# A change to a kernel

A Trainium2 kernel in raw Bass. Each change is traced through the code before it is run; then its result is given, and at the end why.

## The inputs

From the reference program:

~~~python
kernel_name = 'mk_conv_attn_hybrid_d2_conv_nchw256_r4_ddac19'
~~~

The reference program's inputs, by name, type and shape:

~~~text
x: float32 [4, 64, 56, 56]
L0_conv_w1c: float32 [32, 64]
L0_conv_b1c: float32 [32]
L0_conv_w2c: float32 [32, 64]
L0_conv_b2c: float32 [32]
L0_conv_w3c: float32 [64, 64]
L0_conv_b3c: float32 [64]
L0_conv_bn1_g: float32 [32]
L0_conv_bn1_b: float32 [32]
L0_conv_bn1_m: float32 [32]
L0_conv_bn1_v: float32 [32]
L0_conv_cw1: float32 [32, 32]
L0_conv_bn2_g: float32 [32]
L0_conv_bn2_b: float32 [32]
L0_conv_bn2_m: float32 [32]
L0_conv_bn2_v: float32 [32]
L0_conv_cw2: float32 [8, 32]
L0_conv_cw2_b: float32 [8]
L1_attn_att_w: float32 [192]
L1_attn_z_w: float32 [64, 128]
L1_attn_z_b: float32 [64]
L1_attn_r_w: float32 [64, 128]
L1_attn_r_b: float32 [64]
L1_attn_f_w: float32 [64, 128]
L1_attn_f_b: float32 [64]
L1_ffn_Wg: float32 [64, 8]
L1_ffn_bg: float32 [8]
L1_ffn_W1: float32 [8, 64, 256]
L1_ffn_b1: float32 [8, 256]
L1_ffn_W2: float32 [8, 256, 64]
L1_ffn_b2: float32 [8, 64]
~~~

## The kernel

This version passes the check below. Parts that the changes do not touch are left out, as marked.

~~~python
from contextlib import ExitStack
import numpy as np
import concourse.bass as bass
from concourse import mybir
F32 = mybir.dt.float32
F16 = mybir.dt.float16
ALU = mybir.AluOpType
ACT = mybir.ActivationFunctionType
AX = mybir.AxisListType
B, C, H, W = 4, 64, 56, 56
PIX = H * W
PAIRS = B // 2
# ... lines 13 to 15 left out
NH, SP = 8, 8
NQ = 4
ROWS = 8
CH = ROWS * W
NCH = H // ROWS
STEPS = 2 * K
# ... lines 22 to 25 left out
BANK = 512
# ... lines 27 to 30 left out
    at, out = 0, {}
# ... lines 32 to 42 left out
def conv_prepare(nc, x, consts, tok_c, cst, tok, x1, x2p, x3st, x3_dram, x3_sent):
    with ExitStack() as ctx:
        def sb(name, shape, dt=F32):
            return ctx.enter_context(nc.sbuf_tensor(name, shape, dt))
        def sem(name):
            return ctx.enter_context(nc.semaphore(name))
# ... lines 49 to 77 left out
        def vec(name):
            a = CONV_COLS["vec"][0] + VEC[name]
            return cst[:, a:a + 1]
        def mat(name, i=0, n=128):
            a = CONV_COLS[name][0] + i * n
            return cst[:, a:a + n]
        with nc.Block() as block:
# ... lines 85 to 104 left out
            def _(v):
                n = [0]
                def link(ins):
                    n[0] += 1
                    ins.then_inc(dve, 1)
                    v.wait_ge(dve, n[0])
# ... lines 111 to 114 left out
                v.tensor_scalar(bnv[:, 1:2], vec("v2"), EPS, None, ALU.add).then_inc(var_ready, 1)
# ... lines 116 to 124 left out
                v.tensor_scalar(cwt[:, :], mat("cw1"), tmp[:, 1:2], None, ALU.mult).then_inc(bn_ready, 1)
                v.wait_ge(cw_turned, 1)
                v.tensor_copy(mat("cw1"), psx[:, 1, 0, 0:128]).then_inc(cw_copied, 1)
# ... lines 128 to 143 left out
                for t in range(PAIRS):
                    v.tensor_scalar(xn[:, t, :], xin[:, t, :], gm[:, t, 0:1], rstd[:, t:t + 1],
                                    ALU.subtract, ALU.mult).then_inc(xn_ready, 1)
# ... lines 147 to 161 left out
            def _(act):
# ... lines 163 to 165 left out
                for k in range(NCH):
# ... lines 167 to 173 left out
                    for s in range(2):
                        x3v = x3st[:, s, 0:PADDED].rearrange("p (r c) -> p r c", c=WP)
                        act.activation(x3v[:, rows, PAD:PAD + W],
                                       ps[:, 2 + s, :].rearrange("p (r c) -> p r c", c=W), ACT.Identity,
                                       bias=vec("b3b" if s else "b3a")).then_inc(evac_done, 1)
            @block.tensor
            def _(pe):
                pe.wait_ge(c_in, 16)
                pe.wait_ge(bn_ready, 1)
                pe.transpose(psx[:, 1, 0, 0:128], cwt[:, :], mat("ident")).then_inc(cw_turned, 1)
# ... lines 184 to 186 left out
                for k in range(NCH):
# ... lines 188 to 191 left out
                    for o, name, i in ((0, "w1", 0), (1, "w2", 0), (2, "w3", 0), (3, "w3", PAIRS)):
                        for t in range(PAIRS):
                            if k == 0 and o == 0:
                                pe.wait_ge(xn_ready, t + 1)
                            part = slice(64 * t, 64 * t + 64)
# ... lines 197 to 200 left out
def conv_main(nc, x, cst, front, win, x3_dram, x3_sent, conv_out, tres_in, last_in, early_added):
    with ExitStack() as ctx:
        def sb(name, shape, dt=F32):
            return ctx.enter_context(nc.sbuf_tensor(name, shape, dt))
        def psum(name, shape):
            return ctx.enter_context(nc.psum_tensor(name, shape, F32))
        def sem(name):
            return ctx.enter_context(nc.semaphore(name))
# ... lines 209 to 233 left out
        top_done = sem("cm_top_done")
# ... lines 235 to 250 left out
        LAST = STEPS - 1
# ... lines 252 to 254 left out
        def mat(name, n=128):
            a = CONV_COLS[name][0]
            return cst[:, a:a + n]
        def vec(name):
            a = CONV_COLS["vec"][0] + VEC[name]
            return cst[:, a:a + 1]
# ... lines 261 to 268 left out
        with nc.Block() as block:
# ... lines 270 to 302 left out
            def _(pool):
                def sub(s):
# ... lines 305 to 311 left out
                    pool.tensor_tensor(diff[:, s % ND, 0:n, :].rearrange("p n (r c) -> p n r c", c=W),
                                       a.rearrange("p n (r c) -> p n r c", c=W), b, ALU.subtract).then_inc(sub_done, 1)
                def shift(s):
                    c, k = divmod(s, STEPS)
                    if k == 0:
                        pool.wait_ge(top_done, 2 * c + 2)
                    pool.tensor_tensor(lg[:, s % RING, :], lg[:, s % RING, :], topb[:, :],
                                       ALU.subtract).then_inc(shift_done, 1)
# ... lines 320 to 330 left out
            def _(v):
# ... lines 332 to 343 left out
                def across(c, turn):
# ... lines 345 to 347 left out
                    v.tensor_tensor(topb[:, :] if turn else top[:, c % 2, :], ps_lg[:, 0:CH], top[:, c % 2, :],
                                    ALU.max).then_inc(top_done, 1)
                def product(s, hs):
# ... lines 351 to 361 left out
                    v.tensor_tensor(prod[:, hs, :, 0:CH].rearrange("p s (r c) -> p s r c", c=W),
                                    ev.rearrange("p s (r c) -> p s r c", c=W), wv, ALU.mult).then_inc(prod_done, 1)
                v.memset(hid[96:128, 1, :, :], 0.0).then_inc(lanes_done, 1)
                v.memset(rden_d[:, :, :], 0.0).then_inc(lanes_done, 1)
                for T in TURNS:
                    c = chunk_at(T, MUL_D)
                    if c is not None:
                        v.wait_ge(wide_out, c + 1)
                        v.tensor_tensor(cout[:, :, :], cout[:, :, :],
                                        rden[:, :].unsqueeze(1).broadcast_to([128, 2, CH]),
                                        ALU.mult).then_inc(out_done, 1)
# ... lines 373 to 387 left out
            def _(act):
# ... lines 389 to 392 left out
                def hidden(s):
# ... lines 394 to 397 left out
                    act.activation(hid[0:n, s % 2, :, :], ps_hid[0:n, :, 0:CH], ACT.Relu,
                                   bias=vec("t2")[0:n]).then_inc(hrelu_done, 1)
# ... lines 400 to 420 left out
                def place(c):
# ... lines 422 to 426 left out
                    for q in range(NQ):
                        part = slice(32 * q, 32 * q + 32)
# ... lines 429 to 455 left out
            def _(pe):
# ... lines 457 to 468 left out
                def logits(s):
# ... lines 470 to 473 left out
                    if k < 2 and c >= 1:
                        pe.wait_ge(top_done, 2 * (c - 1) + k + 1)
# ... lines 476 to 481 left out
                def rotate(c, turn):
                    pe.wait_ge(run_done, min(N, (c + 1) * STEPS + turn))
                    if turn == 1:
                        pe.wait_ge(top_done, 2 * c + 1)
# ... lines 486 to 521 left out
TT = 128
NT = -(-PIX // TT)
LAST = PIX - (NT - 1) * TT
GROUP = 4
NG = -(-NT // GROUP)
E, HID = 8, 256
# ... lines 528 to 534 stand in the diff
    ("w1", E * HID), ("w2", HT * C), ("b1", HT), ("b2", EP), ("wg", 2 * E), ("bg", 2 * E), ("rank", 2 * E),
    ("spread", 2 * EP * 128)])
TVEC = {n: i for i, n in enumerate(["keep", "one", "wa", "wb", "wc", "bz", "br", "bf"])}
def tokens_of_front(front):
    return front[:, 0:PAIRS * PIX].rearrange("p (t n) -> p t n", t=PAIRS)
def second_window(win):
    return win[:, 1, :, :].rearrange("p s n -> p (s n)")[:, 0:PAIRS * PIX].rearrange("p (t n) -> p t n", t=PAIRS)
def columns_of(k):
    return slice(k * CH, (k + 1) * CH) if isinstance(k, int) else bass.ds(k * CH, CH)
def tile_tokens(n):
    return TT if n < NT - 1 else LAST
def group_tiles(g):
    return range(GROUP * g, min(NT, GROUP * (g + 1)))
def attention(nc, tok, tres, xa, xhat, xT, xs, vh, vl, wa, attn, early_added, last_in, t1_dram, in_t, rden_dram):
    with ExitStack() as ctx:
        def sb(name, shape, dt=F32):
            return ctx.enter_context(nc.sbuf_tensor(name, shape, dt))
        def psum(name, shape):
# ... lines 553 to 561 stand in the diff
        DP, DN = 16, CH // 16
# ... lines 563 to 572 stand in the diff
        den = sb("at_den", [DP, DN])
        var = sb("at_var", [128, PAIRS, 2 * NT])
        rstd = sb("at_rstd", [128, PAIRS, 2 * NT])
        mhalf = sb("at_mhalf", [128, 2 * NT])
        flat = attn[:, :, :].rearrange("p b n -> p (b n)")
        sq = flat[:, 0:NT * 128].rearrange("p (n c) -> p n c", c=128)
        hi = [attn[:, B - PAIRS + t, :].bitcast(F16)[:, 0:PIX] for t in range(PAIRS)]
        lo = [attn[:, B - PAIRS + t, :].bitcast(F16)[:, PIX:2 * PIX] for t in range(PAIRS)]
        stage = flat[:, 0:2 * CH].rearrange("p (a n) -> p a n", a=2)
        moved_half = flat[:, 2 * CH:4 * CH].rearrange("p (a n) -> p a n", a=2)
        ps_s = psum("at_ps_s", [128, 2, 2, BANK])
        ps_m = psum("at_ps_m", [128, RB, BANK])
        ps_a = psum("at_ps_a", [128, BANK])
# ... lines 586 to 591 stand in the diff
        turned_out = sem("at_turned_out")
        squared = sem("at_squared")
        var_done = sem("at_var_done")
        mhalf_set = sem("at_mhalf_set")
# ... lines 596 to 603 left out
        spread = [sem(f"at_spread{b}") for b in range(B)]
        v_done = sem("at_v_done")
        vh_done = sem("at_vh_done")
        vl_done = sem("at_vl_done")
        rough_done = sem("at_rough_done")
        rough_max = sem("at_rough_max")
        top_done = sem("at_top_done")
        top_turned = sem("at_top_turned")
        top_half = sem("at_top_half")
        top_in = sem("at_top_in")
# ... lines 614 to 626 left out
        def mat(name, i=0, n=128):
            a = TOK_COLS[name][0] + i * n
            return tok[:, a:a + n]
        def vec(name):
            a = TOK_COLS["tvec"][0] + TVEC[name]
            return tok[:, a:a + 1]
        def tiles(s):
            return range(2 * s, min(NT, 2 * s + 2))
        def prob_of(s):
            return prob_last[:, :].unsqueeze(1) if s == SL - 1 else prob[:, s % NP, :, :]
# ... lines 637 to 649 stand in the diff
            return ps_m[:, g % 2, :] if t == 0 else ps_s[:, 0, g % 2, :]
        def back_bank(t, g):
            if t == 0:
                return ps_a if g % 2 else ps_m[:, RB - 1, :]
            return ps_s[:, 1, g % 2, :]
        def sum_rows(m):
            return slice(64, 128) if m % 2 == 0 else slice(0, 64)
# ... lines 657 to 663 left out
        with nc.Block() as block:
            @block.sync
            def _(sp):
# ... lines 667 to 670 left out
                def stack(t):
                    sp.wait_ge(stored[t], 16)
                    sp.wait_ge(split, NG + t)
                    for i in range(2):
                        part = slice(64 * i, 64 * i + 64)
                        sp.dma_start(xs[0:64, 2 * t + i, :], hi[t][part, :]).then_inc(spread[2 * t + i], 16)
# ... lines 677 to 684 stand in the diff
                        sp.dma_start(halves[:, a, :],
                                     stage[64 * a + C - 1:64 * a + C, n % 2, :]
                                     .rearrange("p (a n) -> p a n", n=DN)).then_inc(gathered, 16)
                    sp.dma_start(moved_half[sum_rows(m), n % 2, :],
# ... lines 689 to 694 left out
                    sp.dma_start(rden[:, :], rden_dram.broadcast_to([128, CH])).then_inc(rden_in, 16)
                stack(0)
                for i in range(B * NCH):
                    if i >= 2:
                        denominators(*divmod(i - 2, NCH), i - 2)
                    maxima(*divmod(i, NCH))
                    if i == 0:
                        stack(1)
                    if i == (B - 1) * NCH:
                        sp.wait_ge(score_done, 2 * NCH * SL)
# ... lines 705 to 711 stand in the diff
                pool.memset(mhalf[:, :], -0.5).then_inc(mhalf_set, 1)
                pool.wait_ge(mhalf_set, 1)
                for t in range(PAIRS):
                    for g in range(NG):
                        w = group_rows(g)
                        rows = slice(2 * GROUP * g, min(2 * NT, 2 * GROUP * (g + 1)))
# ... lines 718 to 720 left out
                def finish(m, k, n, par):
                    at = attn[sum_rows(m), 2 * (m // 2) + 1, columns_of(k)]
# ... lines 723 to 728 left out
                    pool.tensor_tensor(at, at, rden[sum_rows(m), :], ALU.mult).then_inc(divided, 1)
# ... lines 730 to 734 left out
            def _(pe):
                def turn(t, g):
# ... lines 737 to 742 left out
                    for n in group_tiles(g):
                        w = tile_tokens(n)
                        ins = pe.matmul(turn_bank(t, g)[0:w, (n % GROUP) * 128:(n % GROUP) * 128 + 128],
                                        tres[:, t, n * TT:n * TT + w], mat("centre"), start=True, stop=True)
                    ins.then_inc(turned, 1)
                def turn_back(t, g):
# ... lines 749 to 752 left out
                        pe.wait_ge(back_out, t * NG + g - 1)
                    for n in group_tiles(g):
                        w = tile_tokens(n)
                        ins = pe.transpose(back_bank(t, g)[:, (n % GROUP) * TT:(n % GROUP) * TT + w],
# ... lines 757 to 776 stand in the diff
                        pe.wait_ge(exp_done, n * SL + s - 1)
                    t = tiles(s)[a]
                    w = tile_tokens(t)
                    for h, half in enumerate((vh, vl)):
                        ins = pe.matmul(ps_s[0:w, (s + par) % 2, a, 0:CH], xs[:, m, t * TT:t * TT + w],
                                        half[:, m, columns_of(k)], start=(h == 0), stop=(h == 1))
                    if a == len(tiles(s)) - 1:
                        ins.then_inc(score_done, 1)
                def sums(m, n, s, a):
# ... lines 786 to 793 left out
                    ins = pe.matmul(ps_a[64 * a:64 * a + 64, 0:CH], xT[:, m // 2, t, 64 * i:64 * i + 64],
                                    prob_of(s)[:, a, :], start=(t < 2), stop=(t >= NT - 2), tile_position=(0, 64 * a))
                    if a == len(tiles(s)) - 1:
                        ins.then_inc(sum_done, 1)
# ... lines 798 to 803 stand in the diff
                        turn_back(0, g - 2)
                pe.wait_ge(ready, 1)
                pe.wait_ge(back_out, NG)
                for k in range(NCH):
                    if k >= 4:
# ... lines 809 to 825 stand in the diff
                                    sums(m, i - 1, back, a)
                        elif attend and s == 1 and step != (0, 1):
                            for back in range(SL - LAG, SL):
# ... lines 829 to 842 stand in the diff
                            if s < NG:
                                turn(1, s)
                            if 0 <= s - BACK_AFTER < NG:
# ... lines 846 to 855 stand in the diff
                    for a in range(len(tiles(s))):
                        sums(B - 1, B * NCH - 1, s, a)
            @block.scalar
            def _(act):
                def query_half(b, k, u, bank):
# ... lines 861 to 867 stand in the diff
                    for s in range(SL):
                        if step != (0, 0):
                            n = i - 1
                            act.wait_ge(score_done, n * SL + s + 1)
                            if s == SL - 1 and step != (0, 1):
                                act.wait_ge(sum_done, n * SL)
                            elif NP <= s < SL - 1:
                                act.wait_ge(sum_done, n * SL + s - NP + 1)
                            elif s < NP and step != (0, 1):
                                act.wait_ge(sum_done, n * SL + s - NP)
                            a = len(tiles(s))
                            w = tile_tokens(tiles(s)[-1])
                            act.activation(prob_of(s)[0:w, 0:a, :], ps_s[0:w, (s + 1 - par) % 2, 0:a, 0:CH],
                                           ACT.Exp).then_inc(exp_done, 1)
                        else:
                            if s < NG:
                                turn_out(1, s)
                            if 0 <= s - BACK_AFTER < NG:
                                turn_back_out(1, s - BACK_AFTER)
                        if s == PROJECT_AT and b < B - 1:
                            query_half(b + 1, q, i + NCH, ps_m[:, PROJECT_BANK, 0:CH])
                    if step == (0, 0):
                        first_half(1)
# ... lines 891 to 901 left out
                def turn_back_out(t, g):
                    at = group_columns(g)
                    bank = back_bank(t, g)[:, 0:at.stop - at.start]
                    act.wait_ge(back, t * NG + g + 1)
                    act.copy(xhat[:, t, at], bank).then_inc(back_out, 1)
                    if t == 0:
                        act.activation(hi[t][:, at], bank, ACT.Identity, bias=vec("one"),
                                       scale=vec("keep")).then_inc(hi_done, 1)
                def first_half(t):
                    act.wait_ge(back_out, (t + 1) * NG)
                    act.activation(hi[t], xhat[:, t, :], ACT.Identity, bias=vec("one"),
                                   scale=vec("keep")).then_inc(hi_done, 1)
# ... lines 914 to 923 left out
            def _(v):
                n = [0]
                def link(ins):
                    n[0] += 1
                    ins.then_inc(chain, 1)
                    v.wait_ge(chain, n[0])
                def query_rest(b, k, u, bank):
                    v.wait_ge(vh_done, u + 1)
                    v.scalar_tensor_tensor(out=vl[:, b, columns_of(k)], in0=bank, scalar=vbias[:, :],
                                           in1=vh[:, b, columns_of(k)], op0=ALU.add,
                                           op1=ALU.subtract).then_inc(vl_done, 1)
# ... lines 935 to 943 left out
                def variance(t, g):
                    w = group_rows(g)
                    v.wait_ge(turned_out, t * NG + g + 1)
                    link(v.tensor_reduce(var[0:w, t, rows(g)], by_row(sq, g), AX.X, ALU.add))
                    v.tensor_scalar(var[0:w, t, rows(g)], var[0:w, t, rows(g)], 1.0 / C, EPS, ALU.mult,
                                    ALU.add).then_inc(var_done, 1)
                def normalize(t, g):
                    at = by_row(xT[:, t, :, :], g)
                    v.wait_ge(rstd_done, t * NG + g + 1)
                    v.tensor_tensor(at, at, rstd[0:group_rows(g), t, rows(g)].unsqueeze(2).broadcast_to(list(at.shape)),
                                    ALU.mult).then_inc(normed, 1)
                def lower(g):
                    at = group_columns(g)
                    v.wait_ge(hi_done, g + 1)
                    v.scalar_tensor_tensor(out=lo[0][:, at], in0=back_bank(0, g)[:, 0:at.stop - at.start],
                                           scalar=vec("keep"), in1=hi[0][:, at], op0=ALU.mult,
                                           op1=ALU.subtract).then_inc(split, 1)
                def second_half(t):
# ... lines 962 to 967 stand in the diff
                        v.memset(xT[:, t, 0:NT - 1, c], 1.0)
                        ins = v.memset(xT[0:LAST, t, NT - 1:NT, c], 1.0)
                    return ins
# ... lines 971 to 986 stand in the diff
                for t in range(PAIRS):
                    add(t)
                for g in range(NG + 3):
                    if g < NG:
                        variance(0, g)
                    if 1 <= g <= NG:
# ... lines 993 to 998 stand in the diff
                def block_out(n, par):
                    v.wait_ge(sum_done, n * SL + SL)
                    v.wait_ge(divided, n + 1)
                    v.tensor_copy(stage[:, par, :], ps_a[:, 0:CH]).then_inc(sums_out, 1)
                def invert(n):
                    v.wait_ge(gathered, (n + 1) * 32)
# ... lines 1005 to 1037 stand in the diff
                last = B * NCH - 1
                block_out(last, last % 2)
                invert(last)
def gates_and_experts(nc, tok, ffn_c, wa, xhat, xT, attn, tres, in_t, t1_dram, out):
    with ExitStack() as ctx:
        def sb(name, shape, dt=F32):
            return ctx.enter_context(nc.sbuf_tensor(name, shape, dt))
        def sem(name):
            return ctx.enter_context(nc.semaphore(name))
        R = NT * 2
# ... lines 1048 to 1067 left out
        part = sb("ge_part", [128, EP, CH])
# ... lines 1069 to 1124 left out
        def mat(name, i=0, n=128):
            cols, tile = (FFN_COLS, ffn) if name in FFN_COLS else (TOK_COLS, tok)
            a = cols[name][0] + i * n
            return tile[:, a:a + n]
        def vec(name):
            a = TOK_COLS["tvec"][0] + TVEC[name]
            return tok[:, a:a + 1]
# ... lines 1132 to 1149 left out
        with nc.Block() as block:
            @block.sync
            def _(sp):
# ... lines 1153 to 1160 left out
                def body(b, k, u, before):
                    sp.wait_ge(res_done, u + 1)
                    i = b % 2
                    sp.dma_start(bass.AP(tensor=out.tensor, offset=b * C * PIX + k * CH, ap=[[PIX, C], [1, CH]]),
                                 tres[64 * i:64 * i + 64, b // 2, columns_of(k)]).then_inc(sent, 16)
# ... lines 1166 to 1168 left out
            def _(pe):
                def gate_input(n):
# ... lines 1171 to 1173 left out
                    for i in range(2):
                        part = slice(64 * i, 64 * i + 64)
# ... lines 1176 to 1179 left out
                def gate_sums(n):
                    (t, k), j = divmod(n // 3, NCH), n % 3
                    pe.wait_ge(input_done, n + 1)
                    for i in range(2):
                        part = slice(64 * i, 64 * i + 64)
# ... lines 1185 to 1273 left out
                def body(b, k, u, before):
                    def hidden(j):
                        n = order(j // HP2)[j % HP2][0]
                        behind = len(hidden_banks(b, k))
                        if b == 0 and k == WIDE_AT and j < 4:
                            behind = 2
                        if before or j >= behind:
                            pe.wait_ge(gelu_done, u * HT + j - behind + 1)
                        for h, w in enumerate((w1h, w1l)):
                            ins = pe.matmul(ps[:, hidden_bank(b, k, j), 0:CH], w[:, n * 128:(n + 1) * 128],
                                            own16[b // 2][:, b % 2, columns_of(k)], start=(h == 0), stop=(h == 1))
                        ins.then_inc(h_done, 1)
                    if b % 2 == 0 and isinstance(k, int) and k == 0:
                        pe.wait_ge(stacked[b // 2], 64)
                    if b == 0 and k in (0, WIDE_AT):
                        pe.wait_ge(w_out, NG if k == 0 else 2 * NG)
                    size = 2 if narrow(b, k) else HP2
                    for first in range(0, HT, size):
                        group = range(first, first + size)
                        for j in group:
                            hidden(j)
                        if first % HP2 == 0 and first > 0:
                            weights(b, k, u, first // HP2 - 1)
                        elif first == 0 and before:
                            weights(*before, u - 1, EP - 1)
                        for j in group:
                            if j >= HP2:
                                outer(j - HP2, u, before)
                            elif before:
                                outer(HT - HP2 + j, u - 1, True)
                        if HP2 + 2 in group and before:
                            fold(before[0], u - 1)
                        if narrow(b, k):
                            for j in group:
                                aside(k, j)
# ... lines 1309 to 1322 left out
            def _(act):
# ... lines 1324 to 1331 left out
                def turn_out(t, g):
# ... lines 1333 to 1335 left out
                    bank = ps_n[0:w, g % 2, 0:128 * len(tiles)]
# ... lines 1337 to 1340 left out
                def turn_back_out(t, g):
                    at, n = tokens_of(g)
                    act.wait_ge(back, t * NG + g + 1)
                    act.copy(xhat[:, t, at:at + n], back_bank(t, g)[:, 0:n]).then_inc(back_out, 1)
                def first_half(t):
                    act.wait_ge(back_out, (t + 1) * NG)
                    act.copy(hi[t], xhat[:, t, :]).then_inc(hi_done, 1)
# ... lines 1348 to 1355 left out
                for i in range(NB):
# ... lines 1357 to 1362 left out
                    if i == 3:
                        act.wait_ge(ffn_in, 16)
                        act.copy(w1h[:, :], mat("w1", 0, E * HID)).then_inc(cast, 1)
                    if i == 4:
                        act.copy(spread16[:, :], mat("spread", 0, 2 * EP * 128)).then_inc(cast, 1)
# ... lines 1368 to 1386 left out
                def body(b, k, u, before):
                    for j in range(HT):
                        n = order(j // HP2)[j % HP2][0]
                        act.wait_ge(h_done, u * HT + j + 1)
                        if before or j >= NHB:
                            act.wait_ge(o_done, u * EP + j // HP2 - 1)
                        act.activation(hid[:, j % NHB, :], ps[:, hidden_bank(b, k, j), 0:CH], ACT.Gelu,
                                       bias=mat("b1", n, 1)).then_inc(gelu_done, 1)
                        if narrow(b, k):
                            aside(k, j)
# ... lines 1397 to 1399 left out
            def _(v):
                n_dve = [0]
                def link(ins):
                    n_dve[0] += 1
                    ins.then_inc(dve, 1)
                    v.wait_ge(dve, n_dve[0])
                def residual_of_gates(t, k):
# ... lines 1407 to 1414 left out
                    v.scalar_tensor_tensor(out=tres[:, t, at], in0=r, scalar=0.5, in1=tres[:, t, at],
                                           op0=ALU.mult, op1=ALU.add).then_inc(used, 1)
# ... lines 1417 to 1419 left out
                def variance(t, g):
                    w = group_rows(g)
                    v.wait_ge(turned_out, t * NG + g + 1)
                    link(v.tensor_reduce(var[0:w, rows_of(g)], by_row(sq[t], g), AX.X, ALU.add))
                    v.tensor_scalar(var[0:w, rows_of(g)], var[0:w, rows_of(g)], 1.0 / C, EPS, ALU.mult,
                                    ALU.add).then_inc(var_done, 1)
                def normalize(t, g):
                    at = by_row(xT[:, t, :, :], g)
                    v.wait_ge(rstd_done, t * NG + g + 1)
                    v.tensor_tensor(at, at, rstd[0:group_rows(g), rows_of(g)].unsqueeze(2).broadcast_to(list(at.shape)),
                                    ALU.mult).then_inc(normed, 1)
                def second_half(t):
                    v.wait_ge(hi_done, t + 1)
                    v.tensor_tensor(lo[t], xhat[:, t, :], hi[t], ALU.subtract).then_inc(split, 1)
                def biased(t):
                    v.wait_ge(logits_done, (t + 1) * NG)
                    for a, w in ((0, NT - 1), (NT - 1, NT)):
                        p = TT if a == 0 else LAST
                        bg = mat("bg", 0, 2 * E)[0:p].unsqueeze(1).broadcast_to([p, w - a, 2 * E])
                        ins = v.tensor_tensor(lg[0:p, 2 * a:2 * w, :].rearrange("p (n i) e -> p n (i e)", i=2),
# ... lines 1440 to 1455 left out
                def second_expert():
                    largest(1, eq[:, :, :])
                    v.tensor_tensor(best[:, 1, :], best[:, 1, :], best[:, 0, :], ALU.subtract).then_inc(diff_done, 1)
# ... lines 1459 to 1466 left out
                def weights_out(t, g):
                    at, n = tokens_of(g)
                    v.wait_ge(w_half, t * NG + g + 1)
                    v.tensor_tensor(wt[32:48, t, at:at + n], ps_n[0:16, g % 2, 0:n], wt[0:16, t, at:at + n],
                                    ALU.subtract).then_inc(w_out, 1)
# ... lines 1472 to 1474 left out
                for i in range(NB):
# ... lines 1476 to 1480 left out
                    if i == 5:
                        v.wait_ge(cast, 1)
                        v.tensor_tensor(w1l[:, :], mat("w1", 0, E * HID), w1h[:, :], ALU.subtract).then_inc(w1l_done, 1)
# ... lines 1484 to 1514 left out
                def body(b, k, u, before):
                    for ep in range(EP):
                        v.wait_ge(wide_done, u * EP + ep + 1)
                        if before or ep >= 1:
                            v.wait_ge(part_done, u * EP + ep)
                        v.tensor_copy(wide[:, :], ps_w[:, 0:CH]).then_inc(wide_out, 1)
                        v.wait_ge(o_done, u * EP + ep + 1)
                        v.wait_ge(wide_out, u * EP + ep + 1)
                        if ep == 1 and before:
                            residual(*before, u - 1)
                        if before:
                            v.wait_ge(sum_done, u * 3)
                        v.scalar_tensor_tensor(out=part[:, ep, :], in0=ps_o[:, ep % 2, 0:CH], scalar=mat("b2", ep, 1),
                                               in1=wide[:, :], op0=ALU.add,
                                               op1=ALU.mult).then_inc(part_done, 1)
                        if b == 0:
                            aside(k, ep)
# ... lines 1532 to 1539 left out
            def _(pool):
# ... lines 1541 to 1553 left out
                def body(b, k, u, before):
                    if b == 0 and k == 1:
                        root(1, NG - 1)
                    pool.wait_ge(part_done, u * EP + 2)
                    pool.tensor_tensor(total[:, 0, :], part[:, 0, :], part[:, 1, :], ALU.add).then_inc(sum_done, 1)
                    if b == 0 and k == 0:
                        root(1, 0)
                        root(1, 1)
                    pool.wait_ge(part_done, u * EP + 3)
                    pool.wait_ge(sum_done, u * 3 + 1)
                    pool.tensor_tensor(total[:, 0, :], total[:, 0, :], part[:, 2, :], ALU.add).then_inc(sum_done, 1)
                    if b == 0 and k == 0:
                        root(1, 2)
                        root(1, 3)
                    pool.wait_ge(part_done, u * EP + 4)
                    pool.wait_ge(sum_done, u * 3 + 2)
                    if before:
                        pool.wait_ge(total_done, u)
                    pool.tensor_tensor(total[:, 1, :], total[:, 0, :], part[:, 3, :], ALU.add).then_inc(sum_done, 1)
                    if b == 0 and k == 0:
                        root(1, 4)
                        root(1, 5)
                units(pool, body)
def token_constants(w):
# ... lines 1578 to 1582 left out
        at = cols[name][0] + i * a.shape[1]
# ... lines 1584 to 1586 left out
    drop = np.eye(C, dtype=f)
    drop[C - 1, :] = -1.0
    drop[C - 1, C - 1] = 0.0
    put("drop", np.tile(drop, (2, 2)))
# ... lines 1591 to 1621 left out
    v[:, TVEC["wa"]] = np.tile(a[:C], 2)
    v[:C, TVEC["wb"]] = a[C:2 * C]
    v[:, TVEC["wc"]] = np.tile(a[2 * C:], 2)
# ... lines 1625 to 1628 left out
def build(nc, x, conv_c, tok_c, ffn_c, out):
# ... lines 1630 to 1633 left out
    with ExitStack() as whole:
        def sb(name, shape):
            return whole.enter_context(nc.sbuf_tensor(name, shape, F32))
        def sems(name, n):
            return [whole.enter_context(nc.semaphore(f"{name}{i}")) for i in range(n)]
# ... lines 1639 to 1641 left out
        wa = sb("wa", [128, 3 * C])
# ... lines 1643 to 1648 left out
        with nc.sbuf_tensor("cst", [128, CONV_N], F32) as cst:
# ... lines 1650 to 1655 left out
        xhat = second_window(win)
        with nc.sbuf_tensor("attn", [128, B, PIX], F32) as attn:
            with nc.sbuf_tensor("vh", [128, B, PIX], F16) as vh, nc.sbuf_tensor("vl", [128, B, PIX], F16) as vl:
                xs = tres.rearrange("p t n -> p (t n)").bitcast(F16).rearrange("p (b n) -> p b n", b=B)
# ... lines 1660 to 1666 left out
        at = CONV_COLS[name][0] + i * a.shape[1]
# ... lines 1668 to 1723 left out
~~~

## The check

Each version is built for the chip and then run in the instruction-level simulator with its race detector on. The run must end, and the outputs must be finite and agree with the reference within bounds. A version can fail by a data race, a semaphore race, a deadlock, NaN or inf, wrong values, a read of memory that it has not written, or a refusal by the build. The simulator fills memory that was never written with NaN and refuses most reads of bytes that still belong to an earlier tile.

## Change 1, to the kernel above

~~~diff
--- before.py
+++ after.py
@@ -528,7 +528,6 @@
 HT = E * HID // 128
 EP = E // 2
 BACK = 13
-NORM = 112
 TOK_COLS, TOK_N = columns([
     ("ident", 128), ("centre", 128), ("drop", 128), ("wx", 3 * 128), ("wa", 3 * C), ("den", 128), ("fold", C), ("tvec", 12)])
 FFN_COLS, FFN_N = columns([
@@ -553,9 +552,10 @@
             return ctx.enter_context(nc.psum_tensor(name, shape, F32))
         def sem(name):
             return ctx.enter_context(nc.semaphore(name))
-        QT = CH // NORM
-        RO = QT * NCH
-        PER_SLOT = 3
+        QT = 4
+        MAXIMA = NT * NCH
+        LAST_ROUGH = 9
+        BLOCK_AT, INVERT_AT = 2, 4
         RB, TURN_BANK, PROJECT_BANK = 3, 1, 2
         BACK_AFTER = 3
         TURN_AT, PROJECT_AT = 10, 11
@@ -563,10 +563,11 @@
         NP = 3
         prob = sb("at_prob", [128, NP, 2, CH])
         prob_last = sb("at_prob_last", [128, CH])
-        mpart = sb("at_mpart", [NORM, QT, NCH])
-        mtop = sb("at_mtop", [NORM, QT])
-        mrow = sb("at_mrow", [QT, NORM], F16)
-        proj = sb("at_proj", [128, 2, 128])
+        mpart = sb("at_mpart", [TT, QT, NCH])
+        mtop = sb("at_mtop", [TT, QT])
+        mrow = sb("at_mrow", [QT, TT], F16)
+        proj = sb("at_proj", [128, 128])
+        proj16 = sb("at_proj16", [128, 2, 2, C], F16)
         vbias = sb("at_vbias", [128, 1])
         rden = sb("at_rden", [128, CH])
         halves = sb("at_halves", [DP, 2, DN])
@@ -586,6 +587,9 @@
         SL = (NT + 1) // 2
         LAG = 2
         folded = sem("at_folded")
+        proj_set = sem("at_proj_set")
+        proj_folded = sem("at_proj_folded")
+        proj_split = sem("at_proj_split")
         added = sem("at_added")
         stored = [sem(f"at_stored{t}") for t in range(PAIRS)]
         turned = sem("at_turned")
@@ -637,13 +641,21 @@
         def steps(eng, body):
             assert NCH % 2 == 1
             for b in range(B):
-                body(b, 0, b * NCH, b % 2)
-                body(b, 1, b * NCH + 1, (b + 1) % 2)
+                first = b * MAXIMA
+                two = (QT + QT - 1) * NCH
+                body(b, 0, b * NCH, b % 2, first)
+                body(b, 1, b * NCH + 1, (b + 1) % 2, first + QT * NCH)
                 with eng.Fori(0, (NCH - 3) // 2) as pair:
-                    body(b, pair * 2 + 2, pair * 2 + 2 + b * NCH, b % 2)
-                    body(b, pair * 2 + 3, pair * 2 + 3 + b * NCH, (b + 1) % 2)
-                body(b, NCH - 1, (b + 1) * NCH - 1, b % 2)
-            body(B, 0, B * NCH, B % 2)
+                    body(b, pair * 2 + 2, pair * 2 + 2 + b * NCH, b % 2, pair * two + (first + two))
+                    body(b, pair * 2 + 3, pair * 2 + 3 + b * NCH, (b + 1) % 2, pair * two + (first + two + QT * NCH))
+                body(b, NCH - 1, (b + 1) * NCH - 1, b % 2, first + MAXIMA - QT * NCH)
+            body(B, 0, B * NCH, B % 2, None)
+        def query_tiles(b, par):
+            return QT if (b + par) % 2 == 0 else QT - 1
+        def query_rows(q, a):
+            return LAST if isinstance(q, int) and q == NCH - 1 and a == QT - 1 else TT
+        def slot_of(e, b, par):
+            return min(LAST_ROUGH, e // (query_tiles(b, par) - 1))
         def before(b, q, n):
             return (b - 1, NCH + q - n) if isinstance(q, int) and q < n else (b, q - n)
         def turn_bank(t, g):
@@ -677,8 +689,12 @@
                         sp.dma_start(xs[64:128, 2 * t + i, :], lo[t][part, :]).then_inc(spread[2 * t + i], 16)
                 def maxima(b, q):
                     sp.wait_ge(top_half, q + (b * NCH + 1))
-                    sp.dma_start(vh[127:128, b, columns_of(q)].rearrange("p (a t) -> p a t", t=NORM),
-                                 mrow[:, :]).then_inc(top_in, 16)
+                    at = q * CH + C * (q % 2)
+                    whole = QT - 1 if q % 2 or q == NCH - 1 else QT
+                    sp.dma_start(vh[127:128, b, at:at + whole * TT].rearrange("p (a t) -> p a t", t=TT),
+                                 mrow[0:whole, :]).then_inc(top_in, 16)
+                    if q == NCH - 1:
+                        sp.dma_start(vh[127:128, b, PIX - LAST:PIX], mrow[whole:QT, 0:LAST]).then_inc(top_in, 16)
                 def denominators(m, k, n):
                     sp.wait_ge(sums_out, n + 1)
                     for a in range(2):
@@ -705,7 +721,7 @@
                         sp.dma_start(tres[:, 0, :], t1_dram[0]).then_inc(in_t[0], 16)
                 for i in range(B * NCH - 2, B * NCH):
                     denominators(*divmod(i, NCH), i)
-                sp.wait_ge(top_in, 16 * B * NCH)
+                sp.wait_ge(top_in, 16 * (B * NCH + B))
                 sp.wait_ge(rden_in, 16 * B * NCH)
             @block.gpsimd
             def _(pool):
@@ -757,20 +773,27 @@
                                            xT[0:w, t, n, :], mat("ident")[0:w, 0:w])
                     ins.then_inc(back, 1)
                 def project(b, k, bank):
-                    pe.matmul(bank, proj[:, b % 2, :], xhat[:, b // 2, columns_of(k)],
-                              start=True, stop=True).then_inc(v_done, 1)
-                def rough_scores(b, q, i, par, e):
+                    if b == 0:
+                        pe.matmul(bank, proj[:, :], xhat[:, 0, columns_of(k)],
+                                  start=True, stop=True).then_inc(v_done, 1)
+                        return
+                    for h in range(2):
+                        ins = pe.matmul(bank, proj16[:, h, :, :].rearrange("p d c -> p (d c)"), xs[:, b, columns_of(k)],
+                                        start=(h == 0), stop=(h == 1))
+                    ins.then_inc(v_done, 1)
+                def rough_scores(b, q, i, par, base, e):
                     a, kb = divmod(e, NCH)
                     begin = b == 0 and isinstance(q, int) and q == 0
                     if e >= RB:
-                        pe.wait_ge(rough_max, i * RO + e - RB + 1)
+                        pe.wait_ge(rough_max, base + (e - RB + 1))
                     elif e == TURN_BANK and not begin:
                         pe.wait_ge(top_half, i)
                     elif e == PROJECT_BANK and not begin and before(b, q, 1)[0] in range(B - 1):
                         pe.wait_ge(vl_done, i + NCH)
-                    start = q * CH + a * NORM
-                    queries = slice(start, start + NORM) if isinstance(q, int) else bass.ds(start, NORM)
-                    pe.matmul(ps_m[0:NORM, e % RB, 0:CH], vh[:, b, queries], xs[:, b, kb * CH:(kb + 1) * CH],
+                    start = q * CH + (a * TT + (0 if query_tiles(b, par) == QT else C))
+                    w = query_rows(q, a)
+                    queries = slice(start, start + w) if isinstance(q, int) else bass.ds(start, w)
+                    pe.matmul(ps_m[0:w, e % RB, 0:CH], vh[:, b, queries], xs[:, b, kb * CH:(kb + 1) * CH],
                               start=True, stop=True).then_inc(rough_done, 1)
                 def scores(m, k, n, par, s, a):
                     if a == 0 and s < SL - 1 and not (isinstance(n, int) and n == 0 and s < 2):
@@ -798,6 +821,10 @@
                 pe.matmul(ps_s[:, 0, 0, 0:3 * C], mat("drop"), mat("wa", 0, 3 * C), start=True, stop=True)
                 pe.matmul(ps_s[:, 0, 1, 0:1], mat("drop"), vec("wb"), start=True, stop=True).then_inc(folded, 1)
                 for g in range(NG + 2):
+                    if g == 2:
+                        pe.wait_ge(proj_set, 1)
+                        pe.matmul(ps_s[:, 1, 0, 0:C], mat("drop"), proj[:, 0:C], start=True,
+                                  stop=True).then_inc(proj_folded, 1)
                     if g < NG:
                         turn(0, g)
                     if g >= 2:
@@ -809,17 +836,18 @@
                         pe.wait_ge(vl_done, k - 3)
                     project(0, k, first_bank(k))
                 pe.wait_ge(vh_done, NCH)
-                def body(b, q, i, par):
+                def body(b, q, i, par, base):
                     step = (b, q) if isinstance(q, int) else None
                     m, k = before(b, q, 1)
                     late = before(b, q, 2)[0]
                     attend = step != (0, 0)
+                    ro = query_tiles(b, par) * NCH if b < B else 0
                     if step == (0, 1):
                         pe.wait_ge(back_out, PAIRS * NG)
                     if b < B and isinstance(q, int) and q == 0:
                         pe.wait_ge(spread[b], 32)
                     for s in range(SL):
-                        rough = [e for e in range(PER_SLOT * s, PER_SLOT * (s + 1)) if e < RO and b < B]
+                        rough = [e for e in range(ro) if slot_of(e, b, par) == s]
                         if attend and s >= LAG + 1 and (s % 2 == 1 or s == SL - 1):
                             for back in range(s - LAG - s % 2, s - LAG + 1):
                                 for a in range(len(tiles(back))):
@@ -829,14 +857,14 @@
                                 for a in range(len(tiles(back))):
                                     sums(late, i - 2, back, a)
                         if rough:
-                            rough_scores(b, q, i, par, rough[0])
+                            rough_scores(b, q, i, par, base, rough[0])
                         for a in range(2):
                             if attend and a < len(tiles(s)):
                                 if s == 0 and a == 0:
-                                    pe.wait_ge(top_in, i * 16)
+                                    pe.wait_ge(top_in, i * 16 + 16 * b)
                                 scores(m, k, i - 1, 1 - par, s, a)
                             if a + 1 < len(rough):
-                                rough_scores(b, q, i, par, rough[a + 1])
+                                rough_scores(b, q, i, par, base, rough[a + 1])
                         if not attend:
                             if s == 0:
                                 pe.wait_ge(vl_done, NCH)
@@ -846,10 +874,14 @@
                                 turn_back(1, s - BACK_AFTER)
                         if s == TURN_AT and b < B:
                             pe.wait_ge(top_done, i + 1)
-                            pe.transpose(ps_m[0:QT, TURN_BANK, 0:NORM], mtop[:, :],
-                                         mat("ident")[0:NORM, 0:NORM]).then_inc(top_turned, 1)
+                            pe.transpose(ps_m[0:ro // NCH, TURN_BANK, 0:TT], mtop[:, 0:ro // NCH],
+                                         mat("ident")).then_inc(top_turned, 1)
                         if s == PROJECT_AT and b < B - 1:
-                            pe.wait_ge(rough_max, i * RO + RO - 1)
+                            pe.wait_ge(rough_max, base + ro)
+                            if step == (0, 0):
+                                pe.wait_ge(proj_split, 1)
+                            if isinstance(q, int) and q == 0:
+                                pe.wait_ge(spread[b + 1], 32)
                             project(b + 1, q, ps_m[:, PROJECT_BANK, 0:CH])
                 steps(pe, body)
                 for s in range(SL - LAG, SL):
@@ -861,7 +893,7 @@
                     act.wait_ge(v_done, u + 1)
                     act.activation(vh[:, b, columns_of(k)], bank, ACT.Identity,
                                    bias=vbias[:, :]).then_inc(vh_done, 1)
-                def body(b, q, i, par):
+                def body(b, q, i, par, base):
                     step = (b, q) if isinstance(q, int) else None
                     if step == (0, 1):
                         act.wait_ge(ready, 2)
@@ -962,6 +994,12 @@
                     v.wait_ge(hi_done, NG + t)
                     v.scalar_tensor_tensor(out=lo[t], in0=xhat[:, t, :], scalar=vec("keep"), in1=hi[t],
                                            op0=ALU.mult, op1=ALU.subtract).then_inc(split, 1)
+                def split_projection():
+                    v.wait_ge(proj_folded, 1)
+                    both = ps_s[:, 1, 0, 0:C].unsqueeze(1).broadcast_to([128, 2, C])
+                    link(v.tensor_copy(proj16[:, 0, :, :], both))
+                    link(v.tensor_tensor(proj16[:, 1, :, :], both, proj16[:, 0, :, :], ALU.subtract))
+                    v.memset(proj16[:, :, 1, C - 1:C], 0.0).then_inc(proj_split, 1)
                 def ones(t):
                     v.wait_ge(back, (t + 1) * NG)
                     for c in (C - 1, 2 * C - 1):
@@ -971,16 +1009,14 @@
                 for t in range(PAIRS):
                     link(v.memset(xT[LAST:128, t, NT - 1, :], 0.0))
                 v.memset(prob_last[:, :], 0.0).then_inc(prob_zero, 1)
-                link(v.memset(proj[:, :, :], 0.0))
-                for i in range(2):
-                    part = slice(64 * i, 64 * i + 64)
-                    for d in range(2):
-                        ins = v.tensor_scalar(proj[part, i, 64 * d:64 * d + 64], mat("drop")[part, 0:64],
-                                              vec("wc")[part], None, ALU.mult)
+                v.memset(mpart[64:128, QT - 1, :], 0.0)
+                link(v.memset(proj[:, :], 0.0))
+                low = slice(0, 64)
+                for d in range(2):
+                    ins = v.tensor_scalar(proj[low, 64 * d:64 * d + 64], mat("drop")[low, 0:64],
+                                          vec("wc")[low], None, ALU.mult)
                 link(ins)
-                for i in range(2):
-                    part = slice(64 * i, 64 * i + 64)
-                    v.tensor_copy(proj[part, i, 63:64], vec("wa")[part])
+                v.tensor_copy(proj[low, 63:64], vec("wa")[low]).then_inc(proj_set, 1)
                 v.wait_ge(folded, 1)
                 v.tensor_copy(wa[:, :], ps_s[:, 0, 0, 0:3 * C])
                 v.tensor_copy(vbias[:, :], ps_s[:, 0, 1, 0:1]).then_inc(ready, 1)
@@ -993,6 +1029,8 @@
                         normalize(0, g - 1)
                     if g >= 3:
                         lower(g - 3)
+                    if g == 3:
+                        split_projection()
                 for k in range(NCH):
                     query_rest(0, k, k, first_bank(k))
                 ones(0)
@@ -1005,33 +1043,38 @@
                     v.tensor_tensor(den[:, :], halves[:, 0, :], halves[:, 1, :], ALU.add).then_inc(den_summed, 1)
                     v.wait_ge(den_summed, n + 1)
                     v.reciprocal(den[:, :], den[:, :]).then_inc(inverted, 1)
-                def body(b, q, i, par):
+                def body(b, q, i, par, base):
                     step = (b, q) if isinstance(q, int) else None
-                    for e in range(RO):
+                    count = query_tiles(b, par) if b < B else 0
+                    per = max(1, count - 1)
+                    block_at, invert_at = per * BLOCK_AT, per * INVERT_AT + 2
+                    for e in range(count * NCH if b < B else QT * NCH):
+                        a, kb = divmod(e, NCH)
                         if b < B:
-                            v.wait_ge(rough_done, i * RO + e + 1)
-                            v.tensor_reduce(mpart[:, e // NCH, e % NCH:e % NCH + 1], ps_m[0:NORM, e % RB, 0:CH],
+                            w = query_rows(q, a)
+                            v.wait_ge(rough_done, base + (e + 1))
+                            v.tensor_reduce(mpart[0:w, a, kb:kb + 1], ps_m[0:w, e % RB, 0:CH],
                                             AX.X, ALU.max).then_inc(rough_max, 1)
-                        if step == (0, 0) and e % PER_SLOT == PER_SLOT - 1:
-                            if e // PER_SLOT < NG:
-                                variance(1, e // PER_SLOT)
-                            if 1 <= e // PER_SLOT <= NG:
-                                normalize(1, e // PER_SLOT - 1)
-                        if e == PER_SLOT * LAG and step not in ((0, 0), (0, 1)):
+                        if step == (0, 0) and e % per == per - 1:
+                            if e // per < NG:
+                                variance(1, e // per)
+                            if 1 <= e // per <= NG:
+                                normalize(1, e // per - 1)
+                        if e == block_at and step not in ((0, 0), (0, 1)):
                             block_out(i - 2, par)
-                        if e == RO // 2 and step == (0, 1):
+                        if e == invert_at and step == (0, 1):
                             second_half(1)
-                        if e == RO // 2 and step not in ((0, 0), (0, 1)):
+                        if e == invert_at and step not in ((0, 0), (0, 1)):
                             invert(i - 2)
                     if step == (0, 0):
                         ones(1).then_inc(ready, 1)
                     if b < B:
-                        v.wait_ge(rough_max, i * RO + RO)
-                        v.tensor_reduce(mtop[:, :], mpart[:, :, :], AX.X, ALU.max).then_inc(top_done, 1)
+                        v.wait_ge(rough_max, base + count * NCH)
+                        v.tensor_reduce(mtop[:, 0:count], mpart[:, 0:count, :], AX.X, ALU.max).then_inc(top_done, 1)
                         v.wait_ge(top_turned, i + 1)
                         if step != (0, 0):
-                            v.wait_ge(top_in, i * 16)
-                        v.tensor_copy(mrow[:, :], ps_m[0:QT, TURN_BANK, 0:NORM]).then_inc(top_half, 1)
+                            v.wait_ge(top_in, i * 16 + 16 * b)
+                        v.tensor_copy(mrow[0:count, :], ps_m[0:count, TURN_BANK, 0:TT]).then_inc(top_half, 1)
                     if b < B - 1:
                         query_rest(b + 1, q, i + NCH, ps_m[:, PROJECT_BANK, 0:CH])
                 steps(v, body)
~~~

### Trace

1. The diff, hunk by hunk.
 - Constants: `NORM` goes. `QT=4`, `MAXIMA=NT*NCH=175`, `LAST_ROUGH=9`, `BLOCK_AT, INVERT_AT = 2, 4` come in.
 - Buffers: `mpart`, `mtop` and `mrow` are 128 wide. `proj` halves to [128,128]. `proj16` is fp16 [128,2,2,64]. Three semaphores are added.
 - `steps`: a fifth argument `base`, with helpers `query_tiles`, `query_rows` and `slot_of`.
 - sync: `maxima` writes 3 or 4 tiles into row 127 of `vh`, plus a tail DMA at q=6. The final `top_in` count changes.
 - tensor: `project` for b>=1 reads `proj16` and `xs`. `rough_scores` uses tiles of 128. A fold matmul goes into `ps_s[:,1,0]`. Waits are renumbered.
 - scalar: signature only.
 - vector: `split_projection`, a `mpart` memset, a new `proj` set-up and renumbered reductions.

2. Tile cover. With CH=448 and C=64, even q starts at 448q with 4 tiles and ends at 448q+512. Odd q starts at 448q+64 with 3 tiles and ends at 448(q+1). q=6 covers 2688 to 3072 in three tiles, and `query_rows` gives 64 for the fourth, ending at 3136. The total is 4·4+3·3=25=NT. The parity test `(b + par) % 2 == 0` gives QT for par=b%2, which every even q passes in all four kinds of `body` call; odd q passes (b+1)%2 and gets 3.

3. `base` by hand, relative to `first=175b`: q=0 is 0, q=1 is 28, q=2 (pair 0) is 49, q=3 is 77, q=4 is 98, q=5 is 126, and q=6 is 175-28=147. Running sums 28,49,77,98,126,147,175 agree. The next batch starts at 175. Both engines use the same base: `rough_max, base + (e - RB + 1)` on tensor and `rough_done, base + (e + 1)` on vector.

4. Slots. With four tiles, e//3 puts e=27 in slot 9. With three, e//2 puts 18 and 19 in slot 9, and e=20 is clamped to 9, so three entries. The issue code takes `rough[0]` and then `rough[a + 1]` for a=0,1, which covers three. No e is dropped. All precede `TURN_AT=10`.

5. PSUM banks across steps. Is bank 0 free at the next step's e=0? The transpose waits `top_done, i + 1`, and that reduction follows `v.wait_ge(rough_max, base + count * NCH)`, so every bank has been read. e=1 waits `top_half, i`, and e=2 waits `vl_done, i + NCH` after a projection. In a 21-tile step, e=20 uses bank 2 and `project` waits `rough_max, base + ro`. No bank is overwritten early.

6. Look-ahead reads. At even q below 6, tile 3 reads 64 columns of block q+1. For b=0, `pe.wait_ge(vh_done, NCH)` precedes the bodies. For b=1, q=0, i=7: e=0 and e=1 read columns 0..127, whose block 0 is covered by earlier `vl_done` waits. From e=2 on, `vl_done` >= 14 means the whole of `vh[:,1]` is written. Tile 3 begins at e=21, far later.

7. Row 127 written ahead. DMA q=0 writes columns 0..511. Scores at step 1 read block 0, whose top DMA is waited for; rough tiles at q=1 begin at 512. DMA q=1 writes 512..895, and rough q=2 begins at 896. The vector engine's `query_rest` for that batch read row 127 in the previous batch, or before the bodies for b=0. Each DMA follows its own rough reads through rough_done, rough_max, top_done, top_turned and top_half. Block 1's scores run at step 2, after DMAs 0 and 1. Disjoint or ordered in each case.

8. `top_in` counts. Before step (b,q), i main DMAs and b tail DMAs exist, so `i * 16 + 16 * b` is exact: 96 at i=6, 128 at i=7, and 512 at i=28, equal to sync's `16 * (B * NCH + B)`. Can the two q=6 DMAs satisfy a wait by mixing? The Trainium skill (DMA: Bandwidth & Descriptors) warns that two DMAs in flight on one semaphore can fill an intermediate count. The next waited value after 96 is 128, which needs both in full. The vector engine passes 96 before writing `mrow`, and the tensor wait for 96 at s=0 precedes that step's transpose. No intermediate value is waited for.

9. Partial tile. At q=6 only `mpart[0:64,3,:]` is renewed, yet `mtop[:, 0:count]` reduces all 128 rows. Rows 64..127 hold q=4 values and were written at q=0 as well as by the memset. The stale half of `mrow` row 3 is not sent: the source is `mrow[whole:QT, 0:LAST]`. In 3-tile steps the transpose, the copy and the DMA all use three rows.

10. Projection algebra. `proj` has only rows 0..63 nonzero, matching batch 0 in `xhat[:,0]`. The fold gives out[m,c]=proj[m%64,c]-proj[63,c] for m%64<63 and 0 for m%64=63, on both halves since `drop` is tiled. `xs` row 63 is the constant from `vec("one")`, and row 127 is keep·x-hi, a constant too; both meet zero weights. Rows 0..62 and 64..126 sum hi and lo. Column 127 must be zero, and `v.memset(proj16[:, :, 1, C - 1:C], 0.0)` ensures it. Column 63 keeps the `wa` projection. Two fp16 parts for weight and data retain about 22 bits, so values stay close.

11. Operands and ordering of `split_projection`. `tensor_tensor` takes one PSUM input and one SBUF fp16 input, which the Trainium skill on PSUM allows. The first two instructions are linked, and the memset increments `proj_split`. At (0,0) the projection waits `proj_split`. The batch's q=0 waits `spread[b + 1], 32`, both DMAs of that batch. `proj_set` follows the linked `tensor_scalar` pair and the linked memset.

12. Does `ps_s[:,1,0]` clash? The folded results are in `ps_s[:,0,0]` and `[0,1]`, other banks. Turning of t=0 uses `ps_m` and `ps_a`. `first_bank` is left out, and may name this bank. The projections start after `back_out` NG; that follows turning tile group 6, whose normalisation is issued after g=3 on the vector engine, past both linked PSUM reads. The tensor wait on `normed` is in a left-out line, but `back_out` needs turned data of that group anyway.

13. Deadlock in the front. Tensor waits `proj_set` at g=2, set before vector waits `folded`, already issued. Vector at g=3 waits `proj_folded`, issued at tensor g=2 before `turn(0, 2)`. No cycle.

14. Deadlock in the bodies. `block_at` is 6 or 4, both in slot 2; the sums it needs are issued at s=1. Sums for the new block start at s=3, after that slot. `invert_at` is 14 or 10, inside 28 or 21. At b=B, per=1 gives 2 and 6 inside 28. At (0,1), `second_half(1)` runs at e=10, releasing `stack(1)`, which sits after `maxima(0,0)`, so vector's wait on `top_in` 16 is met. `spread[2]` is first needed at (1,0).

15. Aliasing. Sync reloads `tres[:,0,:]`, which lies under `xs` batches 0 and 1, after `score_done` 2·7·13=182. `project(1)` read it in steps 0..6, before those scores on the same in-order tensor queue. Clean.

16. Space: `proj` plus `proj16` is 512+512=1024 bytes, as before; `mrow` grows by 32 bytes. Three semaphores are added. No total can be formed from the printed lines. The gpsimd caller of `finish` is left out; if it went through `steps`, the extra argument would matter, but `finish(m, k, n, par)` at m=B would index `attn` column 5 of 4, so it is not passed there directly.

17. Weighing. No fault follows from the printed lines. The riskiest new access is the look-ahead over the 64 columns of the next block, in `vh` and row 127. It closes on `pe.wait_ge(vl_done, i + NCH)` and `pe.wait_ge(top_in, i * 16 + 16 * b)`. The forecast is a pass, with residual doubt in left-out lines.

Verdict before the run: it passes the check (chance of passing: 86 in 100).

### Result

The version passed the check. It also gave the right result on a Trainium2 chip.

## Why change 1 passed

A near version failed with a semaphore race:

~~~text
SemaphoreRace: PE (I-7748) waits for semaphore $182 at_top_in >= 112, which can be met by SP (I-6205) (incremented it to 112) and also by SP (I-6206) (incremented it to 128): on hardware the wait may pass after either.
~~~

From that version to this one:

~~~diff
--- before.py
+++ after.py
@@ -862,5 +862,5 @@
                             if attend and a < len(tiles(s)):
                                 if s == 0 and a == 0:
-                                    pe.wait_ge(top_in, i * 16 + 16 * m)
+                                    pe.wait_ge(top_in, i * 16 + 16 * b)
                                 scores(m, k, i - 1, 1 - par, s, a)
                             if a + 1 < len(rough):
~~~

The most fragile spot is the count on `top_in`. After this change `maxima` issues a second DMA at `q == NCH - 1`, so each batch adds 7·16+16=128 and not 112.

At step (1,0), i=7, `scores` reads block 6 of batch 0, columns 2688 to 3135. Row 127 there comes wholly from the two DMAs of q=6, the main DMA (2688 to 3071) and the tail DMA (3072 to 3135). `pe.wait_ge(top_in, i * 16 + 16 * b)` asks for 112+16=128, the full total.

The near version had `16 * m`. `before(1, 0, 1)` gives m=0, so it asked for 112. The message says exactly this: `at_top_in >= 112` can be met by SP I-6205 (to 112) or I-6206 (to 128). At 16 per DMA these are the seventh and the eighth DMA on the semaphore, which are the main and the tail DMA of q=6 in batch 0. For q>0, m equals b, so only the q=0 steps of b=1 to 4 differ.

The rule behind the message, for a `>=` wait on DMA increments: an increment that the wait does not count must be ordered after the wait or after the increments that the wait counts. The skill's DMA page gives the chip side: engine completions of two DMAs on one semaphore mix, so 112 could pass with either DMA's bytes missing (not run on a chip). The full total leaves no such choice. The vector wait uses `16 * b` too, and sync ends on 16·(28+4)=512.

The trace in hindsight. The forecast was right. Step 8 decided it: it recounted 96, 128 and 512, asked whether the two q=6 DMAs could mix, and closed that on the wait for 128, which the tensor engine of the near version lacks. Step 17 ranks the look-ahead as riskiest, but cites the same `top_in` line. Steps 10, 12 and 16 leaned on unprinted lines: the values of "keep" and "one", the banks of `first_bank`, and the caller of `finish`. The pass, in the simulator and on the chip, settles these for this version. It also settles the precision estimate of step 10 within the check's bounds.

To carry over. When a change adds a second DMA on a semaphore at some steps, recount every wait on it at the following step, by the number of extra DMAs already issued (`b` at step (b,0), where the batch index of the last DMAs, `m`, is one less), and check that none asks for the value between the two DMAs, unless the second DMA is ordered after that wait or after the first DMA's completion.
